# A change to a kernel

A Trainium2 kernel in Tile for eight cores. Each change is traced through the code before it is run; then its result is given, and at the end why.

## The inputs

From the reference program:

~~~python
kernel_name = 'mk_cond_resid_d2_seqx_r4_eee6aa'
~~~

The reference program's inputs, by name, type and shape, before any split over the cores:

~~~text
x: bfloat16 [8, 512, 256]
cond_8: bfloat16 [8, 8]
L0_cond_skill_gate: bfloat16 [8, 256, 1024]
L0_cond_skill_up: bfloat16 [8, 256, 1024]
L0_cond_skill_down: bfloat16 [8, 1024, 256]
L0_cond_shared_gate: bfloat16 [256, 1024]
L0_cond_shared_up: bfloat16 [256, 1024]
L0_cond_shared_down: bfloat16 [1024, 256]
L1_cond_W_base: bfloat16 [256, 256]
L1_cond_b_base: bfloat16 [256]
L1_cond_As: bfloat16 [8, 16, 256]
L1_cond_Bs: bfloat16 [8, 256, 16]
~~~

## The kernel

This version passes the check below.

~~~python
import concourse.bass as bass
import concourse.tile as tile
from concourse import mybir
from concourse.libnrt import (
    PhysicalAddress,
    get_dma_mask_from_physical,
    logical_to_physical_core_id,
)
BF16 = mybir.dt.bfloat16
F32 = mybir.dt.float32
U32 = mybir.dt.uint32
ACT = mybir.ActivationFunctionType
ALU = mybir.AluOpType
ENG = mybir.EngineType
P = 128
T = 512
H = 256
I = 1024
NI = I // P
CHUNKS = [(0, 128, 4), (128, 128, 4), (256, 112, 4), (368, 96, 4), (464, 48, 8)]
def input_shard_spec():
    mesh = ("core_a", "core_b", "hbm")
    return {"x": (mesh, None, None), "cond_8": (mesh, None)}
def body(nc, tc, cp, wp, pp, osb, ins):
    x, cond = ins["x"], ins["cond_8"]
    sk = [ins["L0_cond_skill_gate"], ins["L0_cond_skill_up"], ins["L0_cond_skill_down"]]
    sh = [ins["L0_cond_shared_gate"], ins["L0_cond_shared_up"], ins["L0_cond_shared_down"]]
    w_base, b_base = ins["L1_cond_W_base"], ins["L1_cond_b_base"]
    As, Bs = ins["L1_cond_As"], ins["L1_cond_Bs"]
    xn = [cp.tile([P, 2, H], BF16, name=f"xn{h}") for h in range(2)]
    xv = x[0].rearrange("(h q p) c -> h p q c", p=P, q=2)
    sw = [
        cp.tile([P, 2, I], BF16, name="swg"),
        cp.tile([P, 2, I], BF16, name="swu"),
        cp.tile([P, NI, H], BF16, name="swd"),
    ]
    condb = cp.tile([P, 8], BF16, name="condb")
    sv = [sh[j].rearrange("(k p) i -> p k i", p=P) for j in range(2)]
    sv.append(sh[2].rearrange("(k p) h -> p k h", p=P))
    def load_s(j, a, b):
        if j < 2:
            nc.sync.dma_start(out=sw[j][:, :, a * P : b * P], in_=sv[j][:, :, a * P : b * P])
        else:
            nc.sync.dma_start(out=sw[j][:, a:b, :], in_=sv[j][:, a:b, :])
    nc.sync.dma_start(out=xn[0][:], in_=xv[0])
    load_s(0, 0, 2)
    load_s(1, 0, 2)
    nc.sync.dma_start(out=xn[1][:], in_=xv[1])
    load_s(0, 2, 8)
    load_s(1, 2, 8)
    load_s(2, 0, 2)
    nc.sync.dma_start(out=condb[:], in_=cond[0:1, :].to_broadcast([P, 8]))
    load_s(2, 2, 4)
    load_s(2, 4, 8)
    warm = cp.tile([P, T], BF16, name="warm")
    nc.vector.memset(warm[:], 0.0)
    tiny = cp.tile([P, 1], BF16, name="tiny")
    nc.scalar.activation(out=tiny[:], in_=warm[:, 0:1], func=ACT.Gelu_apprx_tanh)
    ident = cp.tile([P, P], BF16, name="ident")
    nc.gpsimd.memset(ident[:], 0.0)
    nc.gpsimd.affine_select(
        out=ident[:], in_=ident[:], compare_op=ALU.not_equal, fill=1.0,
        base=0, pattern=[[-1, P]], channel_multiplier=1,
    )
    ones = cp.tile([1, P], BF16, name="ones")
    nc.gpsimd.memset(ones[:], 1.0)
    wb = cp.tile([P, 2, H], BF16, name="wb")
    asb = cp.tile([P, H], BF16, name="asb")
    bsb = cp.tile([P, 2, 8, 16], BF16, name="bsb")
    bb = cp.tile([P, H], BF16, name="bb")
    wer = cp.tile([P, 1], BF16, name="wer")
    wps = pp.tile([P, T], F32, name="wps", tag="g")
    def warm_up(n):
        nc.tensor.matmul(wps[:, 0:n], warm[:, 0:P], warm[:, 0:n], start=True, stop=True)
    for n in (512, 512, 512, 512):
        warm_up(n)
    xT = cp.tile([P, 2, T], BF16, name="xT")
    def transpose_x(q):
        src = xn[q // 2][:, q % 2, :]
        tp = [pp.tile([P, P], BF16, name="tp", tag="misc" if ct else "y") for ct in range(2)]
        for ct in range(2):
            nc.tensor.transpose(tp[ct][:], src[:, ct * P : ct * P + P], ident[:])
        nc.vector.tensor_copy(xT[:, 0, q * P : q * P + P], tp[0][:])
        nc.scalar.activation(out=xT[:, 1, q * P : q * P + P], in_=tp[1][:], func=ACT.Copy)
    cf = cp.tile([P, 8], F32, name="cf")
    mx = cp.tile([P, 8], F32, name="mx")
    mi = cp.tile([P, 8], U32, name="mi")
    dif = cp.tile([P, 2], F32, name="dif")
    we = cp.tile([P, 2], F32, name="we")
    def router():
        nc.vector.tensor_copy(cf[:], condb[:])
        nc.vector.max(out=mx[:], in_=cf[:])
        nc.vector.max_index(out=mi[:], in_max=mx[:], in_values=cf[:])
        nc.vector.tensor_tensor(out=dif[:, 0:1], in0=mx[:, 0:1], in1=mx[:, 1:2], op=ALU.subtract)
        nc.vector.tensor_tensor(out=dif[:, 1:2], in0=mx[:, 1:2], in1=mx[:, 0:1], op=ALU.subtract)
    def weights_of_experts():
        nc.scalar.activation(out=we[:], in_=dif[:], func=ACT.Tanh, scale=0.5)
        nc.vector.tensor_scalar(out=we[:], in0=we[:], scalar1=0.5, scalar2=0.5, op0=ALU.mult, op1=ALU.add)
    def misc_loads():
        nc.sync.dma_start(out=wb[:], in_=w_base.rearrange("(k p) c -> p k c", p=P))
        nc.sync.dma_start(out=asb[:], in_=As.rearrange("e r c -> (e r) c"))
        nc.sync.dma_start(out=bb[:], in_=b_base.rearrange("(a o) -> a o", a=1).to_broadcast([P, H]))
        nc.sync.dma_start(
            out=wer[:], in_=cond.rearrange("a (e o) -> (a e) o", o=1).to_broadcast([8, 16])
        )
        for ot in range(2):
            nc.sync.dma_start(
                out=bsb[:, ot, :, :], in_=Bs[:, ot * P : ot * P + P, :].rearrange("e o r -> o e r")
            )
    ew = []
    def load_experts():
        for e in range(2):
            ev = nc.sync.value_load(mi[0:1, e : e + 1], min_val=0, max_val=7)
            tiles = [
                cp.tile([P, 2, I], BF16, name=f"ewg{e}"),
                cp.tile([P, 2, I], BF16, name=f"ewu{e}"),
                cp.tile([P, NI, H], BF16, name=f"ewd{e}"),
            ]
            for j in range(3):
                nc.sync.dma_start(
                    out=tiles[j][:],
                    in_=sk[j][bass.ds(ev, 1), :, :].rearrange("o (k p) i -> p (o k) i", p=P),
                )
            ew.append(tiles)
            if e == 0:
                misc_loads()
    TS = CHUNKS[-1][0]
    x1a = cp.tile([P, 2, TS], F32, name="x1a")
    hs = cp.tile([P, NI, T], BF16, name="hs")
    def mm2(dst, w, it, a, b):
        for k in range(2):
            nc.tensor.matmul(
                dst, w[:, k, it * P : it * P + P], xT[:, k, a:b],
                start=(k == 0), stop=(k == 1), skip_group_check=True,
            )
    def act_mul(g, u, hh):
        ga = wp.tile(list(g.shape), BF16, name="ga", tag="ga")
        nc.scalar.activation(out=ga[:], in_=g[:], func=ACT.Gelu_apprx_tanh)
        nc.vector.tensor_tensor(out=hh, in0=u[:], in1=ga[:], op=ALU.mult)
    def gu(wg, wu, its, t0, tn, scal, split=1):
        g = pp.tile([P, len(its), tn], F32, name="g", tag="g")
        u = pp.tile([P, len(its), tn], F32, name="u", tag="u")
        for n, it in enumerate(its):
            mm2(g[:, n, :], wg, it, t0, t0 + tn)
        for n, it in enumerate(its):
            mm2(u[:, n, :], wu, it, t0, t0 + tn)
        ga = wp.tile(list(g.shape), BF16, name="ga", tag="ga")
        nc.scalar.activation(out=ga[:], in_=g[:], func=ACT.Gelu_apprx_tanh)
        m = len(its) // split
        hh = [wp.tile([P, m, tn], BF16, name="hh", tag=f"hh{s}") for s in range(split)]
        for s in range(split):
            nc.vector.scalar_tensor_tensor(
                out=hh[s][:], in0=u[:, s * m : s * m + m, :], scalar=scal,
                in1=ga[:, s * m : s * m + m, :], op0=ALU.mult, op1=ALU.mult,
            )
        return lambda n: hh[n // m][:, n % m, :]
    def down(wd, its, rhs, dst, first, last, ht_major=False, own_bank=False, start_at=None):
        order = [(n, ht) for n in range(len(its)) for ht in range(2)]
        if ht_major:
            order.sort(key=lambda a: a[1])
        for n, ht in order:
            it = its[n]
            nc.tensor.matmul(
                dst(ht), wd[:, it, ht * P : ht * P + P], rhs(n),
                start=(first and n == 0 and (own_bank or ht == 0)) or (n, ht) == start_at,
                stop=(last and n == len(its) - 1),
                skip_group_check=True,
            )
    msb = cp.tile([P, 2, H], BF16, name="msb")
    bsT = cp.tile([P, H], BF16, name="bsT")
    def prep_a():
        wsc = cp.tile([P, 1], F32, name="wsc")
        nc.vector.tensor_scalar(out=wsc[:], in0=wer[:], scalar1=2.0, scalar2=None, op0=ALU.mult)
        tp = pp.tile([P, H], BF16, name="tpb", tag="y")
        for ot in range(2):
            nc.tensor.transpose(
                tp[:, ot * P : ot * P + P], bsb[:, ot, :, :].rearrange("p e r -> p (e r)"), ident[:]
            )
        nc.vector.tensor_scalar(out=bsT[:], in0=tp[:], scalar1=wsc[:, 0:1], scalar2=None, op0=ALU.mult)
    def prep_b():
        for ct in range(2):
            mp = pp.tile([P, H], F32, name="mp", tag="y")
            nc.tensor.matmul(mp[:], asb[:, ct * P : ct * P + P], bsT[:], start=True, stop=False,
                             skip_group_check=True)
            for ot in range(2):
                nc.tensor.matmul(
                    mp[:, ot * P : ot * P + P], wb[:, ot, ct * P : ct * P + P], ident[:],
                    start=False, stop=(ot == 1), skip_group_check=True,
                )
            o = (1 - ct) * P
            d = ct * P
            nc.vector.tensor_copy(msb[:, ct, o : o + P], mp[:, o : o + P])
            nc.vector.tensor_tensor(
                out=msb[:, ct, d : d + P], in0=mp[:, d : d + P], in1=ident[:], op=ALU.add
            )
    fins = []
    def final(k, t0, tn, y):
        x1 = wp.tile([P, 2, tn], BF16, name="x1", tag="x1")
        nc.vector.tensor_tensor(out=x1[:], in0=y[:], in1=x1a[:, :, t0 : t0 + tn], op=ALU.add)
        def pe():
            fo = pp.tile([P, H], F32, name="fo", tag="misc")
            for ct in range(2):
                nc.tensor.matmul(
                    fo[:tn, :], x1[:, ct, :], msb[:, ct, :], start=(ct == 0), stop=(ct == 1)
                )
            nc.vector.tensor_tensor(out=osb[k][:tn, :], in0=fo[:tn, :], in1=bb[:tn, :], op=ALU.add)
        fins.append(pe)
    pend = []
    def push(fn, depth=1):
        pend.append(fn)
        while len(pend) > depth:
            pend.pop(0)()
    transpose_x(0)
    transpose_x(1)
    g01 = [pp.tile([P, T], F32, name="g", tag="g") for _ in range(2)]
    u01 = [pp.tile([P, T], F32, name="u", tag="u") for _ in range(2)]
    for q in range(2):
        for it in range(2):
            mm2(g01[it][:, q * P : q * P + P], sw[0], it, q * P, q * P + P)
    mm2(u01[0][:, 0:256], sw[1], 0, 0, 256)
    transpose_x(2)
    transpose_x(3)
    mm2(u01[1][:, 0:256], sw[1], 1, 0, 256)
    for it in range(2):
        mm2(g01[it][:, 256:512], sw[0], it, 256, 512)
        mm2(u01[it][:, 256:512], sw[1], it, 256, 512)
        act_mul(g01[it], u01[it], hs[:, it, :])
    router()
    load_experts()
    yacc = [pp.tile([P, TS], F32, name=f"yacc{ht}", tag="y") for ht in range(2)]
    for it in range(NI):
        if it > 1:
            g = pp.tile([P, T], F32, name="g", tag="misc" if it == 2 else "g")
            u = pp.tile([P, T], F32, name="u", tag="misc" if it == 2 else "u")
            mm2(g[:], sw[0], it, 0, T)
            mm2(u[:], sw[1], it, 0, T)
            act_mul(g, u, hs[:, it, :])
        if it == 2:
            weights_of_experts()
        def dn(it=it):
            down(sw[2], [it], lambda n: hs[:, it, 0:TS], lambda ht: yacc[ht][:], it == 0, it == NI - 1,
                 own_bank=True)
            if it == NI - 1:
                for ht in range(2):
                    nc.vector.tensor_tensor(
                        out=x1a[:, ht, :], in0=yacc[ht][:], in1=xT[:, ht, 0:TS], op=ALU.add
                    )
        push(dn, 2 if it < 6 else 1)
    def filler(a, b):
        down(sw[2], list(range(a, b)), lambda n: hs[:, a + n, TS:T], lambda ht: yl[ht][:], False, False)
    n = 0
    nk = len(CHUNKS)
    for k, (t0, tn, per) in enumerate(CHUNKS):
        lastc = k == nk - 1
        if lastc:
            yl = [pp.tile([P, tn], F32, name=f"yl{ht}", tag="y") for ht in range(2)]
            y = None
        else:
            y = pp.tile([P, 2, tn], F32, name="y", tag="misc" if k in (0, 3) else "y")
        for e in range(2):
            for i0 in range(0, NI, per):
                its = list(range(i0, i0 + per))
                first, end = e == 0 and i0 == 0, e == 1 and i0 + per == NI
                hh = gu(ew[e][0], ew[e][1], its, t0, tn, we[:, e : e + 1],
                        split=1)
                n += 1
                if lastc and end:
                    fins.pop(0)()
                def dn(e=e, its=its, hh=hh, y=y, k=k, t0=t0, tn=tn, end=end, first=first, lastc=lastc):
                    if lastc and first:
                        nc.tensor.matmul(yl[1][:], ident[:], xT[:, 1, t0 : t0 + tn],
                                         start=True, stop=False, skip_group_check=True)
                    down(ew[e][2], its, hh,
                         (lambda ht: yl[ht][:]) if lastc else (lambda ht: y[:, ht, :]),
                         first and not lastc, end, ht_major=lastc and end,
                         start_at=(0, 0) if lastc and first else None)
                    if end and not lastc:
                        final(k, t0, tn, y)
                push(dn)
                if n == 2:
                    prep_a()
                if n == 3:
                    prep_b()
                if fins and not lastc and i0 > 0:
                    fins.pop(0)()
    t0, tn, _ = CHUNKS[-1]
    filler(0, NI)
    pend.pop(0)()
    x1 = [wp.tile([P, tn], BF16, name=f"x1l{ht}", tag=f"x1l{ht}") for ht in range(2)]
    nc.vector.tensor_tensor(out=x1[0][:], in0=yl[0][:], in1=xT[:, 0, t0 : t0 + tn], op=ALU.add)
    nc.scalar.activation(out=x1[1][:], in_=yl[1][:], func=ACT.Copy)
    fo = [pp.tile([P, P], F32, name=f"fol{o}", tag="misc") for o in range(2)]
    for o in range(2):
        nc.tensor.matmul(fo[o][:tn, :], ones[:, 0:tn], bb[0:1, o * P : o * P + P], start=True, stop=False,
                         skip_group_check=True)
    for ct in range(2):
        for o in range(2):
            nc.tensor.matmul(
                fo[o][:tn, :], x1[ct][:], msb[:, ct, o * P : o * P + P],
                start=False, stop=(ct == 1), skip_group_check=True,
            )
    nc.vector.tensor_copy(osb[nk - 1][:tn, 0:P], fo[0][:tn, :])
    nc.scalar.activation(out=osb[nk - 1][:tn, P:H], in_=fo[1][:tn, :], func=ACT.Copy)
def kernel(tc, ins, outs):
    nc = tc.nc
    out = outs[0]
    with (
        tc.tile_pool(name="const", bufs=1) as cp,
        tc.tile_pool(name="work", bufs=3) as wp,
        tc.tile_pool(name="ps", bufs=2, space=bass.MemoryType.PSUM) as pp,
    ):
        recv = cp.tile([P, 8, len(CHUNKS), H], BF16, name="recv")
        osb = [cp.tile([P, H], BF16, name=f"osb{k}") for k in range(len(CHUNKS))]
        with tc.collective(
            replica_groups=[list(range(8))], shared_outs=[recv[:]], sems=len(CHUNKS)
        ) as cc:
            with tc.manual_schedule(engines={ENG.PE, ENG.DVE, ENG.Activation}):
                body(nc, tc, cp, wp, pp, osb, ins)
            for arm in tc.SwitchCoreId([ENG.Pool, ENG.SP], n=512):
                node = arm.node_id_4
                rank = arm.logical % 8
                base = arm.logical - rank
                if rank != 0:
                    dst = PhysicalAddress.from_phys(logical_to_physical_core_id(base, node & 1), node_id=node)
                    mask = get_dma_mask_from_physical(arm.pa.phys, dst.phys)
                    for k, (t0, tn, _) in enumerate(CHUNKS):
                        cc.remote_dma(
                            recv[:tn, rank, k, :], osb[k][:tn, :], remote_sem=cc.sems[k],
                            pid=dst.pnc, routing_id=dst.rid, dma_engine_mask=mask,
                        )
                else:
                    tot = 0
                    cc.wait_entry_barrier(synchronizes=[recv[:]])
                    dst = logical_to_physical_core_id(base, node & 1)
                    for r in range(1, 8):
                        src = logical_to_physical_core_id(base + r, node & 1)
                        tot += bin(get_dma_mask_from_physical(src, dst)).count("1")
                    for k, (t0, tn, _) in enumerate(CHUNKS):
                        nc.sync.dma_start(out=out[0, t0 : t0 + tn, :], in_=osb[k][:tn, :])
                        cc.wait_inc(cc.sems[k], tot, acquire=[recv[:, :, k, :]])
                        nc.sync.dma_start(
                            out=out[1:8, t0 : t0 + tn, :].rearrange("b t c -> t b c"),
                            in_=recv[:tn, 1:8, k, :],
                        )
~~~

## The check

Each version is built for the chip and then run in the instruction-level simulator with its race detector on. The run must end, and the outputs must be finite and agree with the reference within bounds. A version can fail by a data race, a semaphore race, a deadlock, NaN or inf, wrong values, a read of memory that it has not written, or a refusal by the build. The simulator fills memory that was never written with NaN and refuses most reads of bytes that still belong to an earlier tile. Tile gives a tile its slot at its first write; tiles of one tag take their slots in the order in which the code first writes them, while other ready work may be reordered; a deadlock over slots is found when the kernel is built.

## Change 1, to the kernel above

~~~diff
--- before.py
+++ after.py
@@ -246,8 +246,9 @@
                         out=x1a[:, ht, :], in0=yacc[ht][:], in1=xT[:, ht, 0:TS], op=ALU.add
                     )
         push(dn, 2 if it < 6 else 1)
-    def filler(a, b):
-        down(sw[2], list(range(a, b)), lambda n: hs[:, a + n, TS:T], lambda ht: yl[ht][:], False, False)
+    def filler(a, b, start_at=None):
+        down(sw[2], list(range(a, b)), lambda n: hs[:, a + n, TS:T], lambda ht: yl[ht][:], False, False,
+             start_at=start_at)
     n = 0
     nk = len(CHUNKS)
     for k, (t0, tn, per) in enumerate(CHUNKS):
@@ -265,15 +266,14 @@
                         split=1)
                 n += 1
                 if lastc and end:
+                    nc.tensor.matmul(yl[1][:], ident[:], xT[:, 1, t0 : t0 + tn],
+                                     start=True, stop=False, skip_group_check=True)
+                    filler(0, 2, start_at=(0, 0))
                     fins.pop(0)()
                 def dn(e=e, its=its, hh=hh, y=y, k=k, t0=t0, tn=tn, end=end, first=first, lastc=lastc):
-                    if lastc and first:
-                        nc.tensor.matmul(yl[1][:], ident[:], xT[:, 1, t0 : t0 + tn],
-                                         start=True, stop=False, skip_group_check=True)
                     down(ew[e][2], its, hh,
                          (lambda ht: yl[ht][:]) if lastc else (lambda ht: y[:, ht, :]),
-                         first and not lastc, end, ht_major=lastc and end,
-                         start_at=(0, 0) if lastc and first else None)
+                         first and not lastc, end, ht_major=lastc and end)
                     if end and not lastc:
                         final(k, t0, tn, y)
                 push(dn)
@@ -284,7 +284,7 @@
                 if fins and not lastc and i0 > 0:
                     fins.pop(0)()
     t0, tn, _ = CHUNKS[-1]
-    filler(0, NI)
+    filler(2, NI)
     pend.pop(0)()
     x1 = [wp.tile([P, tn], BF16, name=f"x1l{ht}", tag=f"x1l{ht}") for ht in range(2)]
     nc.vector.tensor_tensor(out=x1[0][:], in0=yl[0][:], in1=xT[:, 0, t0 : t0 + tn], op=ALU.add)
~~~

### Trace

1. The diff, in order.
 - Hunk 1: `filler` gains `start_at=None` and hands it to `down`. It touches the PSUM tiles `yl[0]`, `yl[1]` (pool tag "y"), and reads `sw[2]` and `hs[:, a + n, TS:T]`.
 - Hunk 2: the identity matmul into `yl[1]` moves from the deferred `dn` to straight code under `if lastc and end:`. After it comes `filler(0, 2, start_at=(0, 0))`, then the old `fins.pop(0)()`. `dn` loses its identity matmul and its `start_at`.
 - Hunk 3: the tail call becomes `filler(2, NI)`.
 - No semaphore, pool, tag or shape is altered.

2. Hunk 1: names and indices. `filler` closes over `yl`, which is assigned in the `if lastc:` branch of the chunk loop.
 - The first call now sits inside that loop, at k=4, e=1. `yl = [pp.tile(...)...]` ran at the top of the k=4 trip, before the `for e` loop, so the name is bound.
 - `CHUNKS[-1]` is (464, 48, 8), so TS=464, `hs[:, a + n, 464:512]` is [128, 48], and `yl[ht]` is [128, 48]. The shapes agree.
 - For `filler(0, 2, ...)`, `its` = [0, 1] and rhs(n) is `hs[:, n, ...]`. The weights are `sw[2][:, 0]` and `sw[2][:, 1]`.
 - For `filler(2, NI)`, `its` = [2..7]. With n=0, `it`=2 and rhs is `hs[:, 2, ...]`; with n=5, `it`=7 and rhs is `hs[:, 7, ...]`.
 - The two calls cover 0..7 once each, with weight and activation index paired. No term is lost or doubled.

3. Hunk 2: when does each block run on PE? `push` keeps one entry at depth 1.
 - Entering k=4, `pend` holds the last `dn` of chunk 3.
 - At k=4, e=0 (`per`=8, so only i0=0): `gu` runs, `first`=True and `end`=False. Nothing is emitted at `if lastc and end:`. `push(dn)` pops chunk 3's `dn`, which calls `final(3, ...)` and appends to `fins`. `pend` = [dn(e=0)].
 - At e=1: `gu` runs, and `end`=True since 0+8 == NI. Then come the identity matmul, `filler(0, 2)` and `fins.pop(0)()`, with `fins` holding chunk 3's closure. `push(dn)` then pops dn(e=0).
 - After the loop: `filler(2, NI)`, then `pend.pop(0)()` runs dn(e=1).
 - So the PE order on `yl` is identity, filler 0-1, expert 0, filler 2-7, expert 1. The question whether dn(e=0) could reach `yl` before its start flag closes on `push(dn)` standing below the moved lines in the same trip.

4. Start flags, matmul by matmul.
 - `yl[1]`: the identity matmul has `start=True`. It writes 128 partitions, so it clears all four quadrants of that bank. It adds xT for ht=1.
 - `filler(0, 2)`: `first`=False, so the first half of the `start` expression is False. (n, ht) = (0, 0) equals `start_at`, so `yl[0]` gets start=True on its first write. (0, 1), (1, 0) and (1, 1) get False and accumulate.
 - dn(e=0): `first and not lastc` is False, and `start_at` is the default None; a tuple never equals None. All 16 matmuls accumulate.
 - `filler(2, NI)` has `start_at=None`: all 12 accumulate.
 - dn(e=1): `ht_major=True`, `first`=False: all 16 accumulate, with stop on n=7.
 - The two groups are open together. The Trainium skill's PSUM page says a `first_mm` matmul clears bits over its whole 2 KiB bank, so the two starts must not share a bank. `yl[0]` and `yl[1]` are separate live PSUM tiles, and each is padded to one bank. The start on `yl[0]` therefore leaves `yl[1]`'s partial sum alone.

5. New neighbour: the chunk 3 `fo` group now runs while the `yl` groups are open. `fo` uses tag "misc", and its `start=(ct == 0)` clears only its own bank. An `fo` group already runs beside an open accumulator: at chunk 3, dn(e=0, i0=0) opens `y`, and the `fins.pop(0)()` after that push emits chunk 2's `fo`. The bank separation closes it here, whatever the group check does.

6. Slots of tag "y", bufs=2. The last first-writes in order are `mp`, `mp`, `y` (k=1), `y` (k=2), `yl[1]`, `yl[0]`. The identity still comes before (0, 0), so the order among tiles is unchanged; only the moment moves earlier on PE.
 - Could the earlier moment wait on something later? `yl[1]` and `yl[0]` need the slots of `y` k=1 and k=2. Their last readers are the DVE adds in `final(1)` and `final(2)`.
 - `final(2)` is emitted at chunk 3's first push, so that add precedes chunk 3's later DVE work and all of chunk 4's.
 - That add needs `x1a`, long written, and a slot of `x1` (bufs=3), of which this is only the third tile. No link leads forward to the moved matmuls, so there is no cycle.

7. In-order engines around the insertion. PE: g/u of e=1, identity, four filler matmuls, chunk 3's `fo`, dn(e=0). DVE: `hh` of e=0, chunk 3's `x1`, `hh` of e=1, chunk 3's `osb` add.
 - The filler waits on none of the chunk 4 DVE work.
 - `fo` waits for `x1` of chunk 3, whose input is chunk 3's `dn`, issued on PE before g/u of e=1.
 - The DVE `hh` of e=1 needs u and `ga` of e=1, both produced ahead of the new matmuls. Nothing circles.

8. Who writes the operands read earlier?
 - `hs[:, 0:2, :]` comes from `act_mul(g01[it], u01[it], hs[:, it, :])` over all 512 columns, and is already read as `hs[:, it, 0:TS]` in the shared phase.
 - `sw[2]` blocks 0-1 come from `load_s(2, 0, 2)`.
 - `xT[:, 1, 464:512]` comes from `transpose_x(3)`, which covers columns 384-511; `ident` is built near the top.
 - All are written before these reads in the code, and Tile tracks the dependencies. The operands are BF16 in SBUF with F32 PSUM output, so TensorE may take them.
 - The inline `t0`, `tn` are the loop's k=4 values, 464 and 48.

9. The tail. `x1[0]` adds `yl[0]` to xT for ht=0. `x1[1]` copies `yl[1]`, which holds xT for ht=1 through the identity. Both reads follow dn(e=1) by data dependence. Each sum has the same terms as before: residual, eight shared blocks, and two experts of eight. Only the fp32 order differs.

10. Weighing. No fault is met in any hunk. The riskiest new access is the early first write of `yl[0]` by `filler(0, 2, start_at=(0, 0))`, since every later write relies on it having started the bank. `(n, ht) == start_at` raises that flag, and `push(dn)`, placed after it, puts dn(e=0) behind it on PE. The forecast is that the version builds, ends and agrees with the reference.

Verdict before the run: it passes the check (chance of passing: 95 in 100).

### Result

The version passed the check.

## Why change 1 passed

A near version read memory that it had not written, or went out of bounds:

~~~text
concourse.bass_interp.WorkerFailure: Worker process crashed during simulation: 1 (exit code 1), 2 (exit code 1), 3 (exit code 1), 4 (exit code 1), 5 (exit code 1), 6 (exit code 1), 7 (exit code 1), 8 (exit code 1)
Worker 1 raised RuntimeError: Attempt to read data for psum tensor yl0_844 (id: 70) accessed memory that's potentially conflicting with
- y_463 (line 259, id: 40)
(The other workers' errors are in this exception's `raised`, and on stderr.)
~~~

From that version to this one:

~~~diff
--- before.py
+++ after.py
@@ -247,6 +247,7 @@
                     )
         push(dn, 2 if it < 6 else 1)
-    def filler(a, b):
-        down(sw[2], list(range(a, b)), lambda n: hs[:, a + n, TS:T], lambda ht: yl[ht][:], False, False)
+    def filler(a, b, start_at=None):
+        down(sw[2], list(range(a, b)), lambda n: hs[:, a + n, TS:T], lambda ht: yl[ht][:], False, False,
+             start_at=start_at)
     n = 0
     nk = len(CHUNKS)
@@ -266,14 +267,12 @@
                 n += 1
                 if lastc and end:
-                    filler(0, 2)
+                    nc.tensor.matmul(yl[1][:], ident[:], xT[:, 1, t0 : t0 + tn],
+                                     start=True, stop=False, skip_group_check=True)
+                    filler(0, 2, start_at=(0, 0))
                     fins.pop(0)()
                 def dn(e=e, its=its, hh=hh, y=y, k=k, t0=t0, tn=tn, end=end, first=first, lastc=lastc):
-                    if lastc and first:
-                        nc.tensor.matmul(yl[1][:], ident[:], xT[:, 1, t0 : t0 + tn],
-                                         start=True, stop=False, skip_group_check=True)
                     down(ew[e][2], its, hh,
                          (lambda ht: yl[ht][:]) if lastc else (lambda ht: y[:, ht, :]),
-                         first and not lastc, end, ht_major=lastc and end,
-                         start_at=(0, 0) if lastc and first else None)
+                         first and not lastc, end, ht_major=lastc and end)
                     if end and not lastc:
                         final(k, t0, tn, y)
~~~

The riskiest place is the first write to each `yl` bank. A matmul without a start flag adds to what the bank holds wherever the written bit is set (the Trainium skill's PSUM page), and `yl` reuses "y" slots of earlier tiles.

In this version PE sees the identity matmul with `start=True` on `yl[1]`, then `filler(0, 2, start_at=(0, 0))`, whose first matmul starts `yl[0]`. `push(dn)` stands below both, so expert 0's `dn` follows and, having lost its own starts, only accumulates. Each bank has one start, on its first write; the two tiles lie in different banks.

In the near version a bare `filler(0, 2)` stood there, while the starts stayed in `dn(e=0)`, popped later. Its first matmul wrote `yl[0]` with no start, so it had to read the old contents. The message names this: a read for `yl0_844` conflicting with `y_463`. Only chunks 1 and 2 put `y` under tag "y"; chunk 1's is the likely one.

Had that read been allowed, the later starts would have discarded the filler's contribution of shared blocks 0 and 1 in both halves (not run). The moved identity matmul and `start_at` are the lines that cure both.

On a chip. No chip run of this version is shown, and a pass in the simulator leaves that open.

The trace in hindsight. Step 4 decided it, with step 3 fixing the PE order that it needs. Recounted: 4 filler matmuls, 16 for expert 0, 12 filler, 16 for expert 1, plus the identity; one start per bank. Step 6's slot order also stands: `y` reaches tag "y" only for chunks 1 and 2. The pass settles the doubts of steps 5 to 7 for the build and simulator: the `fo` group among open `yl` groups, and the earlier slot claim without a deadlock. No step rested on left-out lines.

To carry over. When part of a PSUM accumulation is moved ahead of the matmul that starts it, check for each bank that the start flag moves to the new first write and that no later matmul in the group starts that bank again.
